# A change to a kernel

A Trainium2 kernel in raw Bass. Each change is traced through the code before it is run; then its result is given, and at the end why.

## The inputs

From the reference program:

~~~python
kernel_name = 'mk_xattn_ffn_d1_seqx_r4_7d4b97'
~~~

The reference program's inputs, by name, type and shape:

~~~text
x: float32 [4, 1024, 256]
ctx_1024: float32 [4, 77, 256]
mask_BxS2_bk0: bool [4, 77]
L0_xattn_Wq: float32 [256, 256]
L0_xattn_bq: float32 [256]
L0_xattn_Wk: float32 [256, 256]
L0_xattn_bk: float32 [256]
L0_xattn_Wv: float32 [256, 256]
L0_xattn_bv: float32 [256]
L0_xattn_Wo: float32 [256, 256]
L0_xattn_bo: float32 [256]
L0_ffn_Wr: float32 [256, 8]
L0_ffn_W1: float32 [8, 256, 1024]
L0_ffn_W2: float32 [8, 1024, 256]
~~~

## The kernel

This version passes the check below. Parts that the changes do not touch are left out, as marked.

~~~python
from contextlib import ExitStack
import numpy as np
import concourse.bass as bass
from concourse import mybir
from concourse.alu_op_type import AluOpType as ALU
F32 = mybir.dt.float32
BF16 = mybir.dt.bfloat16
I32 = mybir.dt.int32
U8 = mybir.dt.uint8
ACT = mybir.ActivationFunctionType
AX = mybir.AxisListType
P = 128
B, S, D = 4, 1024, 256
H = 16
DH = D // H
SK = 77
E, FF = 8, 1024
TOK = B * S
CAP = int(1.25 * TOK / E)
KD = D // P
HH = H // KD
HQ = HH // 2
TPG = 4
GT = TPG * P
NG = TOK // GT
GPB = S // GT
CH = -(-HH * SK // P)
PAD = (CH * P - HH * SK)
FC = FF // P
SC = CAP // P
MIN_TILES = 2
BANK = 512
ROW = D + 4
ROUNDS = ((0, 4), (4, 4), (8, 2))
MEAN, RSTD, GATE, TOKEN = D, D + 1, D + 2, D + 3
EPS = 1e-5
MASKED = -3.0e38
PE_MASKED = (3,)
FAR = 65536.0
GPI = 2
def wait(eng, sem, value):
    if isinstance(value, int) and value <= 0:
        return
    eng.wait_ge(sem, value)
class Stage:
    def __init__(self, pair, parity):
        self.pair, self.parity = pair, parity
    def count(self, per, more=0):
        if isinstance(self.pair, int):
            return per * (GPI * self.pair + self.parity) + more
        return self.pair * (GPI * per) + (per * self.parity + more)
    def turns(self, per, more=0):
        return self.pair * per + more
def pipeline(step):
    def at(g):
        return Stage(g // GPI, g % GPI) if 0 <= g < NG else None
    for g in range(-1, NG + 2):
        step(at(g + 1), at(g), at(g - 1), at(g - 2))
def experts(eng, step):
    step(Stage(0, 0), Stage(0, 1))
    step(Stage(0, 1), Stage(1, 0))
    with eng.Fori(1, E // GPI - 1) as pair:
        step(Stage(pair, 0), Stage(pair, 1))
        step(Stage(pair, 1), Stage(pair + 1, 0))
    step(Stage(E // GPI - 1, 0), Stage(E // GPI - 1, 1))
    step(Stage(E // GPI - 1, 1), None)
def windows_of(tiles):
    windows = -(-tiles * P // BANK)
    return tiles * P // windows, windows
def skipped_too(c, tiles):
    return 1 if c < tiles - 1 else SC - tiles + 1
def xattn_moe(nc, x, ctxT, mask, wqT, bq, wkT, bk, wvT, bv, woT, bo, wr, w1, w2, out):
    ctx = ExitStack()
    with ctx:
        def sb(name, shape, dt=F32):
            return ctx.enter_context(nc.sbuf_tensor(name, shape, dt))
        def sem(name):
            return ctx.enter_context(nc.semaphore(name))
        slots_dram = nc.dram_tensor("slot_rows", (E * CAP, ROW), F32, kind="Internal").ap()
        ident = sb("ident", [P, P])
        before = sb("before", [P, P], BF16)
        ones = sb("ones", [P, P], BF16)
        headmask = sb("headmask", [P, HH])
        zeros = sb("zeros", [P, ROW])
        token_no = sb("token_no", [P, TOK // P])
        rank = sb("rank", [P, TPG, E])
        neg_half = sb("neg_half", [P, TPG])
        wq_sb = sb("wq_sb", [P, KD, D])
        wk_sb = sb("wk_sb", [P, KD, D])
        wv_sb = sb("wv_sb", [P, KD, D])
        wo_sb = sb("wo_sb", [P, KD, D])
        wr_sb = sb("wr_sb", [P, KD, P])
        bq_sb = sb("bq_sb", [P, KD])
        bk_sb = sb("bk_sb", [P, KD])
        bv_sb = sb("bv_sb", [P, D])
        bo_sb = sb("bo_sb", [P, D])
        ctx_sb = sb("ctx_sb", [P, KD, B * SK])
        mask_u8 = sb("mask_u8", [P, B * SK], U8)
        mask_add = sb("mask_add", [P, B, SK])
        mask_row = sb("mask_row", [P, B, HQ * SK], BF16)
        x_sb = sb("x_sb", [P, TOK // P, D])
        kT = sb("kT", [P, KD, B * SK])
        kblk_mem = sb("kblk_mem", [P, B * KD * HH * SK])
        v_nat = sb("v_nat", [SK, B, D])
        vblk_mem = sb("vblk_mem", [P, B * KD * CH * P])
        v_now = sb("v_now", [P, KD * CH, P])
        xn = sb("xn", [P, TPG, D])
        xnT = sb("xnT", [P, KD, GT])
        qT = [sb(f"qT{i}", [P, KD, GT]) for i in range(GPI)]
        probs = [sb(f"probs{i}", [P, H * SK + PAD]) for i in range(2)]
        rowmax = sb("rowmax", [P, 2, H])
        sums = sb("sums", [P, TPG, H])
        rsum = sb("rsum", [P, TPG, H])
# ... lines 114 to 164 left out
        sc_ps = ctx.enter_context(nc.psum_tensor("sc_ps", [P, 4, 512], F32))
        pt = [ctx.enter_context(nc.psum_tensor(f"pt{i}", [P, 512], F32)) for i in range(2)]
        wk = [ctx.enter_context(nc.psum_tensor(f"wk{i}", [P, 512], F32)) for i in range(2)]
        scores = sc_ps[:, :, 0:HQ * SK].rearrange("p q (h k) -> p q h k", h=HQ)
        k_loaded = sem("k_loaded")
        v_loaded = sem("v_loaded")
        wq_loaded = sem("wq_loaded")
        w_attn_loaded = sem("w_attn_loaded")
        x_loaded = [sem(f"x_loaded{i}") for i in range(GPI)]
        v_placed = sem("v_placed")
# ... lines 175 to 180 left out
        y_sent = [sem(f"y_sent{i}") for i in range(GPI)]
        consts_set = sem("consts_set")
        consts_cut = sem("consts_cut")
        mask_ready = sem("mask_ready")
        kT_ps = sem("kT_ps")
        kT_ready = sem("kT_ready")
        kblk_ready = sem("kblk_ready")
        v_ps = sem("v_ps")
        v_nat_ready = sem("v_nat_ready")
        vblk_zeroed = sem("vblk_zeroed")
        v_now_ready = sem("v_now_ready")
# ... lines 192 to 200 left out
        q_ready = sem("q_ready")
# ... lines 202 to 237 left out
        base_ready = sem("base_ready")
        totals_ps = sem("totals_ps")
        tiles_step = sem("tiles_step")
        tiles_ready = sem("tiles_ready")
        t_slots_ready = sem("t_slots_ready")
        empty_ready = sem("empty_ready")
        dest_ready = sem("dest_ready")
        tT_slots_ps = sem("tT_slots_ps")
        tT_slots_ready = sem("tT_slots_ready")
        hidden_ps = sem("hidden_ps")
        hidden_ready = [sem(f"hidden_ready{i}") for i in range(2)]
        y_ps = sem("y_ps")
        y_ready = sem("y_ready")
        x_tiles = x.rearrange("b s d -> (b s) d").rearrange("(t p) d -> p t d", p=P)
        out_rows = out.rearrange("b s d -> (b s) d")
        out_tiles = out_rows.rearrange("(t p) d -> p t d", p=P)
        V_PARTS = KD * (HH + sum(1 for h in range(HH) if h * SK // P != ((h + 1) * SK - 1) // P))
        WQ_LOADS = 2
        ATTN_W_LOADS = 3
        K_LOADS = 3
        V_LOADS = 3
        def group(s, j=0, n=TPG):
            t = TPG * (GPI * s.pair + s.parity) + j
            return slice(t, t + n)
        def by_tiles(eng, e, body):
            if isinstance(e.pair, int):
                n = GPI * e.pair + e.parity
                cell = tiles_used[0:1, n:n + 1]
            else:
                cell = tiles_used[0:1, bass.ds(e.pair * GPI + e.parity, 1)]
            used = eng.value_load(cell, min_val=MIN_TILES, max_val=SC)
            for tiles in range(MIN_TILES, SC + 1):
                with eng.If(used == tiles):
                    body(tiles)
        block = ctx.enter_context(nc.Block())
        waits_passed = sem("waits_passed")
        def wait_alone(eng, sem, value):
            wait(eng, sem, value)
            if not isinstance(value, int):
                eng.sem_inc(waits_passed, 1)
        @block.sync
        def _(sp):
            def load_x(s):
                wait(sp, x_loaded[s.parity], s.turns(16))
                sp.dma_start(x_sb[:, group(s), :], x_tiles[:, group(s), :]).then_inc(x_loaded[s.parity], 16)
            sp.sem_inc(base_stored, 16)
            load_x(Stage(0, 0))
            sp.dma_start(wq_sb[:, :, :], wqT.rearrange("(k p) n -> p k n", p=P)).then_inc(wq_loaded, 16)
            sp.dma_start(bq_sb[:, :], bq[:, :]).then_inc(wq_loaded, 16)
            sp.dma_start(wo_sb[:, :, :], woT.rearrange("(k p) n -> p k n", p=P)).then_inc(w_attn_loaded, 16)
            sp.dma_start(bo_sb[:, :], bo.rearrange("(a n) -> a n", a=1).broadcast_to([P, D])).then_inc(w_attn_loaded, 16)
            sp.wait_ge(consts_set, 1)
            sp.dma_start(wr_sb[:, :, 0:E], wr.rearrange("(k p) e -> p k e", p=P)).then_inc(w_attn_loaded, 16)
            load_x(Stage(0, 1))
            for g in range(GPI, NG):
                load_x(Stage(g // GPI, g % GPI))
            sp.wait_ge(v_nat_ready, B // 2)
            sp.wait_ge(vblk_zeroed, 1)
            for h in range(HH):
                r = h * SK
                while r < (h + 1) * SK:
                    end = min((h + 1) * SK, (r // P + 1) * P)
                    for m in range(KD):
                        c, k0 = m * CH + r // P, r - h * SK
                        cols = (m * HH + h) * DH
                        sp.dma_start(vblk[r % P:r % P + end - r, :, c, h * DH:(h + 1) * DH],
                                     v_nat[k0:k0 + end - r, :, cols:cols + DH]).then_inc(v_placed, 16)
                    r = end
            sp.wait_ge(consts_set, 1)
            sp.dma_start(slots_dram.rearrange("(p s) r -> p s r", p=P),
                         zeros[:, None, :].broadcast_to([P, E * CAP // P, ROW])).then_inc(slots_zeroed, 16)
            def load_weights(e, number):
                sp.dma_start(w1_sb[e.parity], w1[number].rearrange("e (k p) f -> p (e k) f", p=P)).then_inc(w_loaded[e.parity], 16)
                sp.dma_start(w2_sb[e.parity], w2[number].rearrange("e (c p) d -> p (e c) d", p=P)).then_inc(w_loaded[e.parity], 16)
            def step(nxt, cur, prev, old):
                number = GPI * old.pair + old.parity if old and isinstance(old.pair, int) else None
                if number == NG - 3:
                    sp.wait_ge(v_now_ready, B)
                    load_weights(Stage(0, 0), slice(0, 1))
                if number == NG - 2:
                    sp.wait_ge(scores_ready, TOK // P)
                    load_weights(Stage(0, 1), slice(1, 2))
                if number == NG - 1:
                    for par in range(GPI):
                        sp.wait_ge(rows_sent[par], 16 * TOK // P // GPI)
                    for par in range(GPI):
                        load_slots(Stage(0, par))
                if old:
                    wait(sp, base_ready, old.count(1, 2))
                    sp.dma_start(out_tiles[:, group(old), :], base[:, :, :]).then_inc(base_stored, 16)
            def load_slots(e):
                if isinstance(e.pair, int):
                    n = (GPI * e.pair + e.parity) * CAP
                    src = slots_dram[n:n + CAP, :]
                else:
                    src = slots_dram[bass.ds(e.pair * (GPI * CAP) + e.parity * CAP, CAP), :]
                wait(sp, y_ready, e.count(SC, -SC))
                sp.dma_start(srow[e.parity], src.rearrange("(s p) r -> p s r", p=P)).then_inc(srow_loaded[e.parity], 16)
            pipeline(step)
            with sp.Fori(1, E // GPI) as pair:
                for par in range(GPI):
                    e = Stage(pair, par)
                    load_slots(e)
                    wait(sp, y_ps, e.count(SC, -SC))
                    load_weights(e, bass.ds(pair * GPI + par, 1))
            sp.wait_ge(base_stored, 16 * (NG + 1))
        @block.gpsimd
        def _(pool):
            pool.sem_inc(rows_free, GPI)
            pool.sem_inc(scales_ready, 1)
            pool.sem_inc(base_ready, 1)
            pool.memset(zeros[:, :], 0.0)
            pool.memset(wr_sb[:, :, :], 0.0).then_inc(consts_set, 1)
            pool.memset(ident[:, :], 1.0)
            pool.memset(before[:, :], 1.0)
            pool.memset(ones[:, :], 1.0)
            pool.memset(headmask[:, :], 1.0)
            pool.memset(taken[:, :], 0.0).then_inc(taken_ready, 1)
            for q in probs:
                pool.memset(q[:, H * SK:], 0.0)
            pool.memset(neg_half[:, :], -0.5)
            pool.memset(mask_row[:, :, :], 0.0).then_inc(consts_set, 1)
            pool.wait_ge(consts_set, 2)
            pool.affine_select(out=ident[:, :], in_=ident[:, :], compare_op=ALU.is_equal, fill=0.0,
                               base=0, pattern=[[-1, P]], channel_multiplier=1)
            pool.affine_select(out=before[:, :], in_=before[:, :], compare_op=ALU.is_gt, fill=0.0,
                               base=0, pattern=[[1, P]], channel_multiplier=-1)
            pool.iota(token_no[:, :], [[P, TOK // P]], base=1, channel_multiplier=1,
                      allow_small_or_imprecise_dtypes=True)
            pool.iota(rank[:, :, :], [[0, TPG], [-1, E]], base=E, channel_multiplier=0,
                      allow_small_or_imprecise_dtypes=True)
            pool.affine_select(out=headmask[:, :], in_=headmask[:, :], compare_op=ALU.is_ge, fill=0.0,
                               base=0, pattern=[[-DH, HH]], channel_multiplier=1).then_inc(consts_cut, 1)
            pool.wait_ge(consts_cut, 1)
            pool.affine_select(out=headmask[:, :], in_=headmask[:, :], compare_op=ALU.is_ge, fill=0.0,
                               base=DH - 1, pattern=[[DH, HH]], channel_multiplier=-1).then_inc(consts_cut, 1)
            def inverse_std(s, var, moments, y, yy, result, step, steps, mv):
                def then(k, ins):
                    ins.then_inc(step, 1)
                    (wait_alone if k == 4 else wait)(pool, step, s.count(steps, k))
                wait_alone(pool, moments, s.count(1, 1))
                then(1, pool.tensor_scalar(var[:, :], mv[:, :, 1], EPS, None, ALU.add))
                then(2, pool.tensor_tensor(y[:, :], var[:, :], neg_half[:, :], ALU.pow))
                then(3, pool.tensor_tensor(yy[:, :], y[:, :], y[:, :], ALU.mult))
                then(4, pool.tensor_tensor(yy[:, :], yy[:, :], var[:, :], ALU.mult))
                then(5, pool.tensor_scalar(yy[:, :], yy[:, :], -0.5, 1.5, ALU.mult, ALU.add))
                return pool.tensor_tensor(result, y[:, :], yy[:, :], ALU.mult)
            def rstd_first(s):
                wait(pool, xn_ready, s.count(1))
                inverse_std(s, var1, moments1, y1, yy1, rstd1[:, :], rstd1_step, 5, mv1).then_inc(rstd1_ready, 1)
            def spread_rsum(s):
                wait(pool, rsum_ready, s.count(1, 1))
                wait_alone(pool, rsumT_ps, s.count(KD))
                pool.tensor_copy(rsum_wide[:, :, :].rearrange("p t (h d) -> p t h d", h=H),
                                 rsum[:, :, :, None].broadcast_to([P, TPG, H, DH])).then_inc(rsum_wide_ready, 1)
            def add_output_bias(s):
                wait(pool, xn_ready, s.count(1, 1))
                pool.tensor_tensor(x_sb[:, group(s), :], x_sb[:, group(s), :],
                                   bo_sb[:, None, :].broadcast_to([P, TPG, D]), ALU.add).then_inc(xb_ready, 1)
            def second_rstd(s):
                r = rows[s.parity]
                inverse_std(s, var2, moments2, y2, yy2, rstd2[:, :], rstd2_step, 8, mv2).then_inc(rstd2_step, 1)
                wait_alone(pool, rstd2_step, s.count(8, 6))
                pool.tensor_copy(r[:, :, RSTD], rstd2[:, :]).then_inc(rstd2_step, 1)
                pool.tensor_copy(r[:, :, MEAN], mv2[:, :, 0]).then_inc(rstd2_step, 1)
            def base_scales(s):
                r = rows[s.parity]
                wait_alone(pool, base_ready, s.count(1, 1))
                pool.tensor_scalar(drop[:, :], keep[:, :], 1.0, None, ALU.subtract).then_inc(base_step, 1)
                pool.wait_ge(base_step, s.count(2, 1))
                pool.tensor_tensor(drs[:, :], drop[:, :], r[:, :, RSTD], ALU.mult).then_inc(base_step, 1)
                wait_alone(pool, base_step, s.count(2, 2))
                pool.tensor_scalar(scale_b[:, :], drs[:, :], -1.0, 1.0, ALU.mult, ALU.add)
                pool.tensor_tensor(shift_b[:, :], drs[:, :], r[:, :, MEAN], ALU.mult).then_inc(scales_ready, 1)
            def rows_without_expert(s):
                wait_alone(pool, scales_ready, s.count(1, 2))
                wait_alone(pool, base_stored, s.count(16, 16))
                for j in range(TPG):
                    last = pool.tensor_scalar(base[:, j, :], rows[s.parity][:, j, 0:D], scale_b[:, j:j + 1], shift_b[:, j:j + 1],
                                              ALU.mult, ALU.add)
                last.then_inc(base_ready, 1)
            def dispatch(s):
                wait_alone(pool, route_ready, s.count(1, 1))
                for j in range(TPG):
                    pool.indirect_dma_start(slots_dram, bass.IndirectOffsetOnAxis(ap=slot[s.parity][:, j:j + 1], axis=0),
                                            rows[s.parity][:, j, :], None, bounds_check=E * CAP - 1,
                                            oob_is_err=False).then_inc(rows_sent[s.parity], 16)
            def step(nxt, cur, prev, old):
                if prev and old is None:
# ... lines 427 to 431 left out
                if cur is None and nxt:
                    for b in range(B):
                        for m in range(KD):
                            if b == 0 and m == 0:
                                pool.wait_ge(kT_ready, KD)
                            pool.tensor_tensor(
                                kblk[:, b, m, :, :],
                                kT[:, m, b * SK:(b + 1) * SK][:, None, :].broadcast_to([P, HH, SK]),
                                headmask[:, :][:, :, None].broadcast_to([P, HH, SK]), ALU.mult).then_inc(kblk_ready, 1)
                    pool.memset(vblk_mem[:, :], 0.0).then_inc(vblk_zeroed, 1)
                    pool.wait_ge(w_attn_loaded, 16 * ATTN_W_LOADS)
                if nxt:
                    add_output_bias(nxt)
# ... lines 445 to 454 left out
            pool.wait_ge(base_stored, 16 * (NG + 1))
            def send_rows(e, following):
                for c in range(SC):
                    if c == 0:
                        wait(pool, dest_ready, e.count(1, 1))
                    wait_alone(pool, y_ready, e.count(SC, c + 1))
                    pool.indirect_dma_start(out_rows, bass.IndirectOffsetOnAxis(ap=dest[e.parity][:, c:c + 1], axis=0),
                                            y_sb[e.parity][:, c, :], None, bounds_check=TOK - 1,
                                            oob_is_err=False).then_inc(y_sent[e.parity], 16)
            experts(pool, send_rows)
            for par in range(GPI):
                pool.wait_ge(y_sent[par], 16 * SC * E // GPI)
        @block.scalar
        def _(act):
            act.dma_start(ctx_sb[:, :, :], ctxT.rearrange("(k p) n -> p k n", p=P)).then_inc(k_loaded, 16)
            act.dma_start(wk_sb[:, :, :], wkT.rearrange("(k p) n -> p k n", p=P)).then_inc(k_loaded, 16)
            act.dma_start(bk_sb[:, :], bk[:, :]).then_inc(k_loaded, 16)
            act.dma_start(wv_sb[:, :, :], wvT.rearrange("(k p) n -> p k n", p=P)).then_inc(v_loaded, 16)
            act.dma_start(bv_sb[:, :], bv.rearrange("(a n) -> a n", a=1).broadcast_to([P, D])).then_inc(v_loaded, 16)
            act.dma_start(mask_u8[:, :], mask.rearrange("(a b) k -> a (b k)", a=1).broadcast_to([P, B * SK])).then_inc(v_loaded, 16)
            def copy_xnT(s):
                for e in range(KD):
                    wait(act, xnT_ps, s.count(KD, e + 1))
                    act.copy(xnT[:, e, :], wk[e][:, :]).then_inc(xnT_ready, 1)
            def bias_queries(s):
                wait(act, wq_loaded, 16 * WQ_LOADS)
                for m in range(KD):
                    wait(act, q_ps, s.count(KD, m + 1))
                    act.activation(qT[s.parity][:, m, :], wk[m][:, :], ACT.Identity,
                                   bias=bq_sb[:, m:m + 1]).then_inc(q_ready, 1)
            def exponentials(s, j):
                wait(act, shifted, s.count(TPG, j + 1))
                act.activation(probs[j % 2][:, 0:H * SK], probs[j % 2][:, 0:H * SK], ACT.Exp).then_inc(probs_ready, 1)
            def copy_probsT(s, j, rounds=range(3)):
                for r in rounds:
                    c0, n = ROUNDS[r]
                    wait(act, probsT_ps, s.count(3 * TPG, 3 * j + r + 1))
                    act.copy(probsT[s.parity][:, c0:c0 + n, j * P:(j + 1) * P],
                             pt[r % 2][:, 0:n * P].rearrange("p (c q) -> p c q", c=n)).then_inc(probsT_ready, 1)
            def copy_attn(s, m):
                wait(act, attn_ps, s.count(KD, m + 1))
                wait(act, attnT_ready, s.count(KD, m - 1))
                act.copy(attnU[:, m, :], wk[0][:, :]).then_inc(attnU_ready, 1)
            def place_values(s):
                src = vblk[:, s.pair, :, :]
                wait(act, v_placed, 16 * V_PARTS)
                wait(act, attn_ps, s.count(KD))
                act.copy(v_now[:, :, :], src).then_inc(v_now_ready, 1)
            def copy_tT(s):
                for k in range(KD):
                    wait(act, tT_ps, s.count(KD, k + 1))
                    act.copy(tT[:, k, :], wk[k][:, :]).then_inc(tT_ready, 1)
# ... lines 507 to 542 left out
            def copy_tT_slots(e):
                wait(act, tT_slots_ps, e.count(3, 1))
                act.copy(tT_slots[:, 0, 0:4 * P], pt[0][:, :]).then_inc(tT_slots_ready, 1)
                wait(act, tT_slots_ps, e.count(3, 2))
                act.copy(tT_slots[:, 1, 0:4 * P], pt[1][:, :]).then_inc(tT_slots_ready, 1)
                wait(act, tT_slots_ps, e.count(3, 3))
                act.copy(tT_slots[:, :, 4 * P:5 * P],
                         pt[0][:, 0:KD * P].rearrange("p (k s) -> p k s", k=KD)).then_inc(tT_slots_ready, 1)
            copy_tT_slots(Stage(0, 0))
            act.wait_ge(tiles_ready, 1)
            def rectify_hidden(e, following):
                def rectify(tiles):
                    n, windows = windows_of(tiles)
                    for f in range(0, FC, 3 - windows):
                        part = windows * f
                        wait(act, hidden_ps, e.count(2 * FC, 2 // windows * (part + 1)))
                        act.activation(hidden[:, f, 0:n], sc_ps[:, part % 4, 0:n],
                                       ACT.Relu).then_inc(hidden_ready[0], 3 - windows)
                by_tiles(act, e, rectify)
                if following:
                    copy_tT_slots(following)
            experts(act, rectify_hidden)
        @block.vector
        def _(dve):
            def scale_keys():
                for m in range(KD):
                    dve.wait_ge(kT_ps, m + 1)
                    dve.tensor_scalar(kT[:, m, :], wk[m][:, 0:B * SK], bk_sb[:, m:m + 1], float(DH) ** -0.5,
                                      ALU.add, ALU.mult).then_inc(kT_ready, 1)
            def prepare_mask():
                dve.wait_ge(v_loaded, 16 * V_LOADS)
                dve.tensor_scalar(mask_add[:, :, :], mask_u8[:, :].rearrange("p (b k) -> p b k", b=B),
                                  MASKED, None, ALU.mult).then_inc(mask_ready, 1)
                dve.wait_ge(consts_set, 2)
                dve.tensor_scalar(mask_row[0:1, :, :].rearrange("p b (h k) -> p b h k", h=HQ),
                                  mask_u8[0:1, :].rearrange("p (b k) -> p b k", b=B)[:, :, None, :].broadcast_to([1, B, HQ, SK]),
                                  MASKED, None, ALU.mult).then_inc(mask_ready, 1)
                dve.wait_ge(mask_ready, 2)
            def bias_values():
                for i in range(B // 2):
                    dve.wait_ge(v_ps, i + 1)
                    dve.tensor_tensor(v_nat[:, 2 * i:2 * i + 2, :], pt[i][0:SK, :].rearrange("p (b n) -> p b n", b=2),
                                      bv_sb[0:SK, None, :].broadcast_to([SK, 2, D]), ALU.add).then_inc(v_nat_ready, 1)
            def first_moments(s):
                wait(dve, x_loaded[s.parity], s.turns(16, 16))
                wait(dve, moments1, s.count(1))
                for j in range(TPG):
                    last = dve.bn_stats(bn1[:, j, :], x_sb[:, group(s, j, 1), :].rearrange("p a d -> p (a d)"))
                last.then_inc(bn1_done, 1)
                wait_alone(dve, bn1_done, s.count(1, 1))
                for j in range(TPG):
                    last = dve.bn_aggr(mv1[:, j, :], bn1[:, j, :])
                last.then_inc(moments1, 1)
            def first_norm(s):
                wait(dve, rstd1_ready, s.count(1, 1))
                wait(dve, xnT_ps, s.count(KD))
                for j in range(TPG):
                    last = dve.tensor_scalar(xn[:, j:j + 1, :], x_sb[:, group(s, j, 1), :], mv1[:, j, 0:1], rstd1[:, j:j + 1],
                                             ALU.subtract, ALU.mult)
                last.then_inc(xn_ready, 1)
            def mask_scores(s, j):
                if j in PE_MASKED:
                    return
                add = mask_add[:, s.pair, :]
                wait(dve, scores_ready, s.count(TPG, j + 1))
                wait(dve, probsT_ps, s.count(3 * TPG, 3 * (j - 1)))
                wait(dve, sums_ready, s.count(TPG, j - 1))
                dve.tensor_tensor(by_head(j), scores, add[:, None, None, :].broadcast_to([P, 4, HQ, SK]),
                                  ALU.add).then_inc(scores_read, 1)
                wait(dve, scores_read, s.count(TPG, j + 1))
            def by_head(j):
                return probs[j % 2][:, 0:H * SK].rearrange("p (q h k) -> p q h k", q=4, h=HQ)
            def shift_scores(s, j):
                m = rowmax[:, j % 2, :]
                if j in PE_MASKED:
                    src = scores
                    wait(dve, scores_ready, s.count(TPG, j + 1))
# ... lines 620 to 624 left out
                wait(dve, rowmax_ready, s.count(TPG, j + 1))
                dve.tensor_tensor(by_head(j), src, m.rearrange("p (q h) -> p q h", q=4)[:, :, :, None].broadcast_to([P, 4, HQ, SK]),
                                  ALU.subtract).then_inc(shifted, 1)
                if j in PE_MASKED:
                    wait(dve, shifted, s.count(TPG, j + 1))
                    dve.sem_inc(scores_read, 1)
            def sum_probs(s, j):
                wait(dve, probs_ready, s.count(TPG, j + 1))
                if j == 0:
                    wait(dve, rsum_ready, s.count(1))
                dve.tensor_reduce(sums[:, j, :], probs[j % 2][:, 0:H * SK].rearrange("p (h k) -> p h k", h=H),
                                  AX.X, ALU.add).then_inc(sums_ready, 1)
            def invert_sums(s):
                wait(dve, sums_ready, s.count(TPG, TPG))
                wait(dve, rsum_wide_ready, s.count(1))
                dve.reciprocal(rsum[:, :, :], sums[:, :, :]).then_inc(rsum_ready, 1)
            def normalise_attn(s, m):
                wait(dve, attnU_ready, s.count(KD, m + 1))
                wait(dve, rsumT_ps, s.count(KD, m + 1))
                wait(dve, proj_ps, s.count(2))
                dve.tensor_tensor(attnT[:, m, :], attnU[:, m, :], pt[1 - m][:, :], ALU.mult).then_inc(attnT_ready, 1)
            def add_residual(s):
                r = rows[s.parity]
                wait(dve, xb_ready, s.count(1, 1))
                wait(dve, rows_free, s.count(1, 1))
                wait(dve, base_ready, s.count(1))
                for h in range(2):
                    wait(dve, proj_ps, s.count(2, h + 1))
                    dve.tensor_tensor(r[:, 2 * h:2 * h + 2, 0:D], wk[h][:, :].rearrange("p (t d) -> p t d", t=2),
                                      x_sb[:, group(s, 2 * h, 2), :], ALU.add).then_inc(x1_ready, 1)
            def second_moments(s):
                r = rows[s.parity]
                wait(dve, x1_ready, s.count(2, 2))
                wait(dve, t_ready, s.count(1))
                for j in range(TPG):
                    last = dve.bn_stats(bn2[:, j, :], r[:, j, 0:D])
                last.then_inc(bn2_done, 1)
                wait_alone(dve, bn2_done, s.count(1, 1))
                for j in range(TPG):
                    last = dve.bn_aggr(mv2[:, j, :], bn2[:, j, :])
                last.then_inc(moments2, 1)
            def second_norm(s):
                r = rows[s.parity]
                wait(dve, rstd2_step, s.count(8, 8))
                wait(dve, tT_ps, s.count(KD))
                for j in range(TPG):
                    last = dve.tensor_scalar(t_sb[:, j, :], r[:, j, 0:D], r[:, j, MEAN:MEAN + 1], r[:, j, RSTD:RSTD + 1],
                                             ALU.subtract, ALU.mult)
                last.then_inc(t_ready, 1)
            def choose(s):
                def then(k, ins):
                    ins.then_inc(choice_step, 1)
                    dve.wait_ge(choice_step, s.count(3, k))
                logits = wk[1][:, :].rearrange("p (t c) -> p t c", t=TPG)[:, :, 0:E]
                wait(dve, logits_ps, s.count(1, 1))
                then(1, dve.tensor_reduce(lmax[:, :], logits, AX.X, ALU.max))
                dve.tensor_tensor(lsh[:, :, :], logits, lmax[:, :, None].broadcast_to([P, TPG, E]),
                                  ALU.subtract).then_inc(lsh_ready, 1)
                dve.wait_ge(lsh_ready, s.count(1, 1))
                then(2, dve.scalar_tensor_tensor(cand[:, :, :], lsh[:, :, :], 0.0, rank[:, :, :], ALU.is_equal, ALU.mult))
                then(3, dve.tensor_reduce(cmax[:, :], cand[:, :, :], AX.X, ALU.max))
                dve.tensor_tensor(onehot[:, :, :], cand[:, :, :], cmax[:, :, None].broadcast_to([P, TPG, E]),
                                  ALU.is_equal).then_inc(onehot_ready, 1)
            def place(s):
                def then(k, ins):
                    ins.then_inc(place_step, 1)
                    dve.wait_ge(place_step, s.count(3, k))
# ... lines 692 to 699 left out
                then(1, dve.tensor_scalar(first[:, :], cmax[:, :], float(-CAP), float(E * CAP), ALU.mult, ALU.add))
                dve.tensor_tensor(taken[:, :], taken[:, :], group_taken[:, :], ALU.add).then_inc(taken_ready, 1)
                dve.reciprocal(pmax[:, :], esum[:, :])
                then(2, dve.tensor_reduce(pos[:, :], posm[:, :, :], AX.X, ALU.add))
# ... lines 704 to 754 left out
            def normalise_slots(e):
                r = srow[e.parity]
                wait(dve, srow_loaded[e.parity], e.turns(16, 16))
                wait(dve, tT_slots_ps, e.count(3))
                for c in range(SC):
                    last = dve.tensor_scalar(t_slots[:, c, :], r[:, c, 0:D], r[:, c, MEAN:MEAN + 1], r[:, c, RSTD:RSTD + 1],
                                             ALU.subtract, ALU.mult)
                last.then_inc(t_slots_ready, 1)
            def destinations(e):
                r = srow[e.parity]
                wait(dve, y_sent[e.parity], e.turns(16 * SC))
                wait(dve, dest_ready, e.count(1))
                dve.tensor_scalar(empty[:, :], r[:, :, TOKEN], 0.0, FAR, ALU.is_equal, ALU.mult).then_inc(empty_ready, 1)
                dve.wait_ge(empty_ready, e.count(1, 1))
                dve.scalar_tensor_tensor(dest[e.parity][:, :], r[:, :, TOKEN], -1.0, empty[:, :],
                                         ALU.add, ALU.add).then_inc(dest_ready, 1)
            dve.wait_ge(totals_ps, 1)
            tiles_before = None
            for i, full in enumerate(range(MIN_TILES, SC)):
                result = tiles_used if full == SC - 1 else tiles_f[i % 2]
                if i == 0:
                    last = dve.tensor_scalar(result[:, :], wk[0][:, 0:E], float(full * P), float(MIN_TILES), ALU.is_gt, ALU.add)
                else:
                    dve.wait_ge(tiles_step, i)
                    last = dve.scalar_tensor_tensor(result[:, :], wk[0][:, 0:E], float(full * P), tiles_before[:, :],
                                                    ALU.is_gt, ALU.add)
                last.then_inc(tiles_ready if full == SC - 1 else tiles_step, 1)
                tiles_before = result
            dve.wait_ge(tiles_ready, 1)
            normalise_slots(Stage(0, 0))
            def expert_step(e, following):
                def rectify_and_weigh(tiles):
                    n, windows = windows_of(tiles)
                    for f in range(2 - windows, FC, 3 - windows):
# ... lines 789 to 791 left out
                        wait(dve, hidden_ps, e.count(2 * FC, 2 // windows * (part + 1)))
                        dve.tensor_scalar(hidden[:, f, (windows - 1) * n:windows * n], sc_ps[:, part % 4, 0:n],
                                          0.0, None, ALU.max).then_inc(hidden_ready[1], 3 - windows)
                    destinations(e)
                    for c in range(tiles):
                        wait(dve, y_ps, e.count(SC, c + 1))
                        dve.scalar_tensor_tensor(y_sb[e.parity][:, c, :], wk[(SC * e.parity + c) % 2][:, 0:D],
                                                 srow[e.parity][:, c, GATE:GATE + 1], srow[e.parity][:, c, 0:D],
                                                 ALU.mult, ALU.add).then_inc(y_ready, skipped_too(c, tiles))
                by_tiles(dve, e, rectify_and_weigh)
            experts(dve, expert_step)
        @block.tensor
        def _(pe):
            pe.wait_ge(k_loaded, 16 * K_LOADS)
            for m in range(KD):
                for k in range(KD):
                    last = pe.matmul(wk[m][:, 0:B * SK], wk_sb[:, k, m * P:(m + 1) * P], ctx_sb[:, k, :],
                                     start=(k == 0), stop=(k == KD - 1))
                last.then_inc(kT_ps, 1)
            pe.wait_ge(consts_cut, 2)
            pe.wait_ge(kT_ready, KD)
            def values(first):
                pe.wait_ge(v_loaded, 16 * V_LOADS)
                for b in range(first, first + 2):
                    for k in range(KD):
                        last = pe.matmul(pt[b // 2][0:SK, (b % 2) * D:(b % 2 + 1) * D], ctx_sb[:, k, b * SK:(b + 1) * SK],
                                         wv_sb[:, k, :], start=(k == 0), stop=(k == KD - 1))
                    if b % 2:
                        last.then_inc(v_ps, 1)
            def transpose_xn(s):
                wait(pe, xn_ready, s.count(1, 1))
                wait(pe, x1_ready, s.count(2, -2))
                wait(pe, q_ready, s.count(KD))
                for k in range(KD):
                    for j in range(TPG):
                        last = pe.transpose(wk[k][:, j * P:(j + 1) * P], xn[:, j, k * P:(k + 1) * P], ident[:, :])
                    last.then_inc(xnT_ps, 1)
            def queries(s):
                wait(pe, wq_loaded, 16 * WQ_LOADS)
                wait(pe, xnT_ready, s.count(KD, KD))
                for m in range(KD):
                    for k in range(KD):
                        last = pe.matmul(wk[m][:, :], wq_sb[:, k, m * P:(m + 1) * P], xnT[:, k, :],
                                         start=(k == 0), stop=(k == KD - 1))
                    last.then_inc(q_ps, 1)
            def score(s, j):
                if j == 0:
                    wait(pe, q_ready, s.count(KD, KD))
                mrow, krow = mask_row[:, s.pair, :], kflat[:, s.pair, :, :]
                wait(pe, scores_read, s.count(TPG, j))
                if j == PE_MASKED[0]:
                    wait(pe, mask_ready, 2)
                for q in range(4):
                    m, c = q // 2, (q % 2) * HQ * SK
                    if j in PE_MASKED:
                        pe.matmul(sc_ps[:, q, 0:HQ * SK], ones[:, :], mrow, start=True, stop=False)
                    last = pe.matmul(sc_ps[:, q, 0:HQ * SK], qT[s.parity][:, m, j * P:(j + 1) * P],
                                     krow[:, m, c:c + HQ * SK], start=j not in PE_MASKED, stop=True)
                last.then_inc(scores_ready, 1)
            def transpose_probs(s, j, rounds=range(3)):
                wait(pe, probs_ready, s.count(TPG, j + 1))
                if j == 1 and 0 in rounds:
                    wait(pe, attnT_ready, s.count(KD))
                for r in rounds:
                    c0, n = ROUNDS[r]
                    wait(pe, probsT_ready, s.count(3 * TPG, 3 * j + (1 if r == 2 else 0)))
                    for i in range(n):
                        m, c = (c0 + i) // CH, (c0 + i) % CH
                        at = m * HH * SK + c * P
                        last = pe.transpose(pt[r % 2][:, i * P:(i + 1) * P], probs[j % 2][:, at:at + P], ident[:, :])
                    last.then_inc(probsT_ps, 1)
            def transpose_rsum(s, running):
                wait(pe, rsum_wide_ready, s.count(1, 1))
                wait(pe, probsT_ready, s.count(3 * TPG, 3 * TPG + (3 if running else 0)))
                for m in range(KD):
                    for j in range(TPG):
                        last = pe.transpose(pt[1 - m][:, j * P:(j + 1) * P], rsum_wide[:, j, m * P:(m + 1) * P], ident[:, :])
                    last.then_inc(rsumT_ps, 1)
# ... lines 870 to 882 left out
            def project(s, halves=range(2)):
                wait(pe, attnT_ready, s.count(KD, KD))
                for h in halves:
                    if h == 1:
                        wait(pe, posm_ready, s.count(1))
                    for j in range(2):
                        for m in range(KD):
                            last = pe.matmul(wk[h][:, j * D:(j + 1) * D], attnT[:, m, (2 * h + j) * P:(2 * h + j + 1) * P],
                                             wo_sb[:, m, :], start=(m == 0), stop=(m == KD - 1))
                    last.then_inc(proj_ps, 1)
            def transpose_t(s, following):
                wait(pe, t_ready, s.count(1, 1))
                if following:
                    wait(pe, attnU_ready, s.count(KD, KD + 1))
                for k in range(KD):
                    for j in range(TPG):
                        last = pe.transpose(wk[k][:, j * P:(j + 1) * P], t_sb[:, j, k * P:(k + 1) * P], ident[:, :])
                    last.then_inc(tT_ps, 1)
            def router_logits(s):
                wait(pe, tT_ready, s.count(KD, KD))
                for k in range(KD):
                    last = pe.matmul(wk[1][:, :], wr_sb[:, k, :], tT[:, k, :], start=(k == 0), stop=(k == KD - 1))
                last.then_inc(lgT_ps, 1)
            def transpose_logits(s):
                wait(pe, lgT_ready, s.count(1, 1))
                for j in range(TPG):
                    last = pe.transpose(wk[1][:, j * P:(j + 1) * P], lgT[:, j * P:(j + 1) * P], ident[:, :])
                last.then_inc(logits_ps, 1)
            def count_before(s):
                wait(pe, onehot_ready, s.count(1, 1))
                wait(pe, taken_ready, s.count(1, 1))
                dst = wk[1][:, 0:TPG * E]
                pe.matmul(dst, before[:, :], onehot[:, :, :], start=True, stop=False)
                for j in range(TPG):
                    pe.matmul(wk[1][:, j * E:(j + 1) * E], ones[:, :], taken[:, :], start=False, stop=False)
                for j in range(1, TPG):
                    for i in range(j):
                        last = pe.matmul(wk[1][:, j * E:(j + 1) * E], ones[:, :], onehot[:, i, :], start=False,
                                         stop=(j == TPG - 1 and i == j - 1))
                last.then_inc(prefix_ps, 1)
            def step(nxt, cur, prev, old):
# ... lines 924 to 929 left out
                if prev:
                    weigh_values(prev, 0, cur is not None)
                if cur:
                    score(cur, 1)
                if cur and prev is None:
                    pe.wait_ge(v_nat_ready, B // 2)
                    pe.wait_ge(w_attn_loaded, 16 * ATTN_W_LOADS)
                if old:
                    transpose_t(old, prev is not None)
                if cur:
                    transpose_probs(cur, 0, (0, 1))
# ... lines 941 to 972 left out
            def transpose_slots(e):
                wait(pe, t_slots_ready, e.count(1, 1))
                wait(pe, tT_slots_ready, e.count(3))
                for k in range(KD):
                    for c in range(4):
                        last = pe.transpose(pt[k][:, c * P:(c + 1) * P], t_slots[:, c, k * P:(k + 1) * P], ident[:, :])
                    last.then_inc(tT_slots_ps, 1)
            def transpose_last_slots(e):
                wait(pe, tT_slots_ready, e.count(3, 1))
                for k in range(KD):
                    last = pe.transpose(pt[0][:, k * P:(k + 1) * P], t_slots[:, 4, k * P:(k + 1) * P], ident[:, :])
                last.then_inc(tT_slots_ps, 1)
            pe.wait_ge(taken_ready, NG + 1)
            pe.wait_ge(x1_ready, 2 * NG)
            pe.matmul(wk[0][:, 0:E], ones[:, :], taken[:, :], start=True, stop=True).then_inc(totals_ps, 1)
            transpose_slots(Stage(0, 0))
            transpose_last_slots(Stage(0, 0))
            pe.wait_ge(tiles_ready, 1)
            def expert_step(e, following):
                def products(tiles):
# ... lines 993 to 1004 left out
                    for half in range(2):
                        wait(pe, hidden_ready[half], e.count(FC, FC))
                    for c in range(tiles):
                        wait(pe, y_ready, e.count(SC, c - 1))
# ... lines 1009 to 1018 left out
def kernel(x, ctx_1024, mask_BxS2_bk0, L0_xattn_Wq, L0_xattn_bq, L0_xattn_Wk, L0_xattn_bk, L0_xattn_Wv, L0_xattn_bv,
# ... lines 1020 to 1034 left out
    args = [nc.dram_tensor(name, a.shape, mybir.dt.from_np(a.dtype), kind="ExternalInput").ap() for name, a in arrays.items()]
    args.append(nc.dram_tensor("out_x", (B, S, D), F32, kind="ExternalOutput").ap())
# ... lines 1037 to 1040 left out
~~~

## The check

Each version is built for the chip and then run in the instruction-level simulator with its race detector on. The run must end, and the outputs must be finite and agree with the reference within bounds. A version can fail by a data race, a semaphore race, a deadlock, NaN or inf, wrong values, a read of memory that it has not written, or a refusal by the build. The simulator fills memory that was never written with NaN and refuses most reads of bytes that still belong to an earlier tile. The race detector takes semaphore waits and drains, with what follows from them, as order. Queue order serves between TensorE's matmuls and transposes, except in the row-tile case below; on another engine it does not order a compute instruction's write after an earlier compute instruction's read, whatever the distance. It also counts as data races, when nothing orders them, two engines on one PSUM bank and 32-partition quadrant, reads included; two matmuls from different row tiles of one tiling mode into one bank and quadrant; and two Pool instructions in which different Q7 cores both read or both write the same 16 partitions, the cores being counted from each operand's start partition. A wait on an engine's compute instruction covers its earlier compute instructions. Most reads of SBUF or PSUM bytes last written under another tensor's name are refused, padding included.

## Change 1, to the kernel above

~~~diff
--- before.py
+++ after.py
@@ -36,6 +36,7 @@
 EPS = 1e-5
 MASKED = -3.0e38
 PE_MASKED = (3,)
+ROW_TILE = 32
 FAR = 65536.0
 GPI = 2
 def wait(eng, sem, value):
@@ -80,6 +81,7 @@
         ident = sb("ident", [P, P])
         before = sb("before", [P, P], BF16)
         ones = sb("ones", [P, P], BF16)
+        tile_heads = sb("tile_heads", [P, P], BF16)
         headmask = sb("headmask", [P, HH])
         zeros = sb("zeros", [P, ROW])
         token_no = sb("token_no", [P, TOK // P])
@@ -355,8 +357,7 @@
             pool.memset(taken[:, :], 0.0).then_inc(taken_ready, 1)
             for q in probs:
                 pool.memset(q[:, H * SK:], 0.0)
-            pool.memset(neg_half[:, :], -0.5)
-            pool.memset(mask_row[:, :, :], 0.0).then_inc(consts_set, 1)
+            pool.memset(neg_half[:, :], -0.5).then_inc(consts_set, 1)
             pool.wait_ge(consts_set, 2)
             pool.affine_select(out=ident[:, :], in_=ident[:, :], compare_op=ALU.is_equal, fill=0.0,
                                base=0, pattern=[[-1, P]], channel_multiplier=1)
@@ -570,14 +571,18 @@
                     dve.tensor_scalar(kT[:, m, :], wk[m][:, 0:B * SK], bk_sb[:, m:m + 1], float(DH) ** -0.5,
                                       ALU.add, ALU.mult).then_inc(kT_ready, 1)
             def prepare_mask():
+                dve.memset(tile_heads[:, :], 0.0).then_inc(mask_ready, 1)
+                dve.wait_ge(mask_ready, 1)
+                for row in range(0, P, ROW_TILE):
+                    last = dve.memset(tile_heads[row:row + 1, :], 1.0)
+                last.then_inc(mask_ready, 1)
                 dve.wait_ge(v_loaded, 16 * V_LOADS)
                 dve.tensor_scalar(mask_add[:, :, :], mask_u8[:, :].rearrange("p (b k) -> p b k", b=B),
                                   MASKED, None, ALU.mult).then_inc(mask_ready, 1)
-                dve.wait_ge(consts_set, 2)
-                dve.tensor_scalar(mask_row[0:1, :, :].rearrange("p b (h k) -> p b h k", h=HQ),
-                                  mask_u8[0:1, :].rearrange("p (b k) -> p b k", b=B)[:, :, None, :].broadcast_to([1, B, HQ, SK]),
+                dve.tensor_scalar(mask_row[:, :, :].rearrange("p b (h k) -> p b h k", h=HQ),
+                                  mask_u8[:, :].rearrange("p (b k) -> p b k", b=B)[:, :, None, :].broadcast_to([P, B, HQ, SK]),
                                   MASKED, None, ALU.mult).then_inc(mask_ready, 1)
-                dve.wait_ge(mask_ready, 2)
+                dve.wait_ge(mask_ready, 4)
             def bias_values():
                 for i in range(B // 2):
                     dve.wait_ge(v_ps, i + 1)
@@ -840,13 +845,20 @@
                 mrow, krow = mask_row[:, s.pair, :], kflat[:, s.pair, :, :]
                 wait(pe, scores_read, s.count(TPG, j))
                 if j == PE_MASKED[0]:
-                    wait(pe, mask_ready, 2)
-                for q in range(4):
-                    m, c = q // 2, (q % 2) * HQ * SK
-                    if j in PE_MASKED:
-                        pe.matmul(sc_ps[:, q, 0:HQ * SK], ones[:, :], mrow, start=True, stop=False)
-                    last = pe.matmul(sc_ps[:, q, 0:HQ * SK], qT[s.parity][:, m, j * P:(j + 1) * P],
-                                     krow[:, m, c:c + HQ * SK], start=j not in PE_MASKED, stop=True)
+                    wait(pe, mask_ready, 4)
+                two = 2 * SK
+                for turn in range(2):
+                    for q in range(4):
+                        m, c = q // 2, q % 2
+                        half = (turn + m) % 2
+                        r = (2 * c + half) * ROW_TILE
+                        rows_of = slice(r, r + ROW_TILE)
+                        dst = sc_ps[:, q, half * two:(half + 1) * two]
+                        if j in PE_MASKED:
+                            pe.matmul(dst, tile_heads[rows_of, :], mrow[rows_of, 0:two], start=True, stop=False)
+                        last = pe.matmul(dst, qT[s.parity][rows_of, m, j * P:(j + 1) * P],
+                                         krow[rows_of, m, (2 * c + half) * two:(2 * c + half + 1) * two],
+                                         start=j not in PE_MASKED, stop=True)
                 last.then_inc(scores_ready, 1)
             def transpose_probs(s, j, rounds=range(3)):
                 wait(pe, probs_ready, s.count(TPG, j + 1))
~~~

### Trace

1. The hunks, in diff order.
- `ROW_TILE = 32`: a constant.
- `tile_heads`: a new SBUF tensor, [128,128] bf16, 256 bytes per partition.
- Pool: the `mask_row` memset goes. The second `consts_set` increment moves to the `neg_half` memset.
- `prepare_mask`: a zero memset of `tile_heads`, four one-row memsets, a full-partition `mask_row` write, no `consts_set` wait, and `mask_ready` ending at 4 instead of 2.
- `score`: the `mask_ready` wait becomes 4. The four matmuls over 128 rows become eight over 32 rows, each writing 154 columns of one `sc_ps` bank. For j=3, eight 32-row mask matmuls join them.

2. `consts_set`. The increments are now on the `wr_sb` memset and the `neg_half` memset, so the total is still 2. The Pool's own `pool.wait_ge(consts_set, 2)` and the SP's `wait_ge(consts_set, 1)` are still reached. The memsets of `ident`, `before`, `ones`, `headmask`, `taken` and the `probs` padding come before `neg_half` on Pool, so the wait covers them. Nothing is left waiting for a third increment.

3. Does the DVE lose order with the removed `dve.wait_ge(consts_set, 2)`? That wait ordered the DVE after the Pool's `mask_row` memset, which is gone. Among the other early Pool writes that the DVE meets later are `rank` and `taken`. First use of either lies far behind `rstd1_ready` in `first_norm`; that increment sits on a Pool instruction issued after both, and a wait on an engine's compute instruction covers its earlier compute instructions. The DVE writes `probs` only in columns 0 to H*SK, while the Pool fills from H*SK up. This closes on `wait(dve, rstd1_ready, s.count(1, 1))`.

4. `prepare_mask` by hand. The zero memset raises `mask_ready` to 1, and the DVE waits for 1 before the ones. Rows 0, 32, 64, 96 are then set; these are disjoint, and each starts at a quadrant boundary. The last raises it to 2. `mask_add` makes 3, `mask_row` 4. All increments come from the DVE in order, and no consumer waits on a value between 1 and 4, so no wait can be met by different increments.

5. Is `mask_row` fully written before it is read? The output is `mask_row[:, :, :]` over 128 partitions, B=4 and HQ*SK=308 columns. The input is `mask_u8`, which the ACT DMA broadcasts to all P partitions and `v_loaded` at 48 covers. The PE reads after `wait(pe, mask_ready, 4)` at the first j=3. That wait is passed once and the values never change. All 128 partitions of `tile_heads` are also written before that wait. bf16 into SBUF is allowed from VectorE.

6. `score` arithmetic. DH=16, HH=8, so two heads fill 32 partitions. Trips, as (q, half, r, output columns):
- turn 0: (0, 0, 0, 0:154), (1, 0, 64, 0:154), (2, 1, 32, 154:308), (3, 1, 96, 154:308);
- turn 1: (0, 1, 32, 154:308), (1, 1, 96, 154:308), (2, 0, 0, 0:154), (3, 0, 64, 0:154).
For q=1, half=0 the keys are columns (2+0)*154 = 308:462, heads 4 and 5, which live on partitions 64 to 95, exactly r=64. `headmask` zeroes every other partition of those columns, so dropping the other 96 rows loses only zeros. All eight (q, half) pairs appear once. The values agree.

7. The mask matmul. On a 32-row slice only row r of `tile_heads` is one, so the product is `mrow[r, :]` once, not 32 times. The mask repeats per head, so `mrow[..., 0:two]` serves both halves. The mask sets `start=True` and the keys add with `start=False`.

8. Does the second turn's `start` damage the first half? The Trainium skill's PSUM page says `first_mm` clears bits over the whole bank in the quadrants written, but not data. Bank 0's first group is finished in issue order before turn 1 starts, so with that order its data would stay. The numbers come out right only if the two groups are kept apart in time.

9. Is anything keeping them apart? `sc_ps` is [P, 4, 512] in fp32, so each q is one 2 KiB bank. Bank 0 is written by `dst = sc_ps[:, 0, 0:154]` from rows 0:32 and then by `sc_ps[:, 0, 154:308]` from rows 32:64. Both outputs span partitions 0 to 127, hence all four quadrants. Both use 32-row tiles of one mode. The same holds for bank 1 (rows 64, then 96), bank 2 (32, then 0) and bank 3 (96, then 64). The turn ordering spreads neighbouring matmuls over four banks, but each bank still receives two row tiles.

10. Could something order the pair transitively? Between bank 0's two writes the queue holds q1 (rows 64), q2 (rows 32) and q3 (rows 96). Row tile 32 carries q2 of turn 0 and then q0 of turn 1, so those two share a tile. But the first write, on tile 0, is tied to that q2 only by queue order across row tiles, which does not serve as order here. No semaphore increment occurs until `last.then_inc(scores_ready, 1)` after all eight, and no PE wait stands between the turns: the only waits, on `q_ready`, `scores_read` and `mask_ready`, precede both loops. The Trainium skill's PSUM page says different row tiles cannot access one bank at the same time and leaves the synchronisation to software. Its TensorE page does say matmuls start and complete in program order, yet it also describes different row groups running concurrently, starting about 4 ns apart, so ordered completion does not separate the accesses. Disjoint columns do not help, since the rule is by bank and quadrant. The pair is unordered, a PSUM conflict.

11. Remaining places. Between successive j, `wait(pe, scores_read, s.count(TPG, j))` orders the next tile's writes after the DVE read. `scores_ready` sits on the last matmul and covers the earlier ones. Operands start at 0, 32, 64 and 96 in both lhsT and rhs, so row positions match. The 256 added bytes are small; the total cannot be formed from the printed lines. Parts of `step`, `weigh_values`, `shift_scores` and `place` are left out, but `score(cur, 1)` is printed, and the missing lines cannot insert waits inside `score`.

12. Weighing. The values, semaphore counts and initialisation hold. The fault is in every call of `score`, from the first group's j=0, and depends on no schedule: bank 0 gets row tile 0 in turn 0 and row tile 32 in turn 1, with nothing between them that counts as order. The forecast is a data race on a `sc_ps` bank at the first score tile. The residual doubt is whether three matmuls in between satisfy the detector.

Verdict before the run: it fails with a data race (chance of passing: 13 in 100).

### Result

The version failed with a data race.

~~~text
PsumBankConflict: PSUM bank conflict (core 0): PE WRITE(sc_ps) and the earlier PE WRITE(sc_ps) both use PSUM bank 0, partitions 0-31, and nothing orders them: the earlier instruction is PE instruction #25 and engine PE is only synchronized with PE instructions through #20. PSUM collision: two Tensor Engine matmuls from different row tiles (stationary operands at SBUF partitions 0 and 32, tiling mode 32x128) write the same PSUM bank quadrant (partitions 0-127 and 0-127) without ordering. The PE array runs different row tiles of one tiling mode concurrently; on trn2 this is NRT error 1004 (PSUM_COLLISION) at 4 or more fp32 columns per matmul and silently wrong sums at 1-2 columns.
Prior Instruction I-4004 :  PE Matmult wait:S[q_ready]>=2 out=[dt.float32@sc_ps_set:[[2048, 128], [1, 154]]] in=[dt.float32@kblk_mem_set:[[4928, 32], [1, 154]], dt.float32@qT0_set:[[1024, 32], [1, 128]]] start_tensor_calc=True stop_tensor_calc=True tile_size=(32, 128) tile_position=(0, 0) 
Current Instruction I-4008 :  PE Matmult out=[dt.float32@sc_ps_set+154:[[2048, 128], [1, 154]]] in=[dt.float32@kblk_mem_set+157850:[[4928, 32], [1, 154]], dt.float32@qT0_set+32768:[[1024, 32], [1, 128]]] start_tensor_calc=True stop_tensor_calc=True tile_size=(32, 128) tile_position=(32, 0) 
~~~

## Trying a fix

Steps 9 and 10 found it: I-4004 (rows 0, columns 0:154) and I-4008 (rows 32, columns 154:308) both write `sc_ps` bank 0 with no wait between. The repair tried here orders turn 1 after turn 0's matmuls; one PE wait between turns covers all four banks.

~~~diff
--- before.py
+++ after.py
@@ -202,4 +202,5 @@
         q_ps = sem("q_ps")
         q_ready = sem("q_ready")
+        turn_done = sem("turn_done")
         scores_ready = sem("scores_ready")
         scores_read = sem("scores_read")
@@ -860,4 +861,7 @@
                                          krow[rows_of, m, (2 * c + half) * two:(2 * c + half + 1) * two],
                                          start=j not in PE_MASKED, stop=True)
+                    if turn == 0:
+                        last.then_inc(turn_done, 1)
+                        wait(pe, turn_done, s.count(TPG, j + 1))
                 last.then_inc(scores_ready, 1)
             def transpose_probs(s, j, rounds=range(3)):
~~~

The increment sits on turn 0's q=3 matmul and covers the earlier three, so every bank's second row tile follows a completed first. Each (group, j) raises `turn_done` once, matching `s.count(TPG, j + 1)`, and only PE uses it. Within a turn the four tiles have separate banks; across j, `scores_read` orders them. The extra semaphore is a small risk, and a later fault in the masked path could still show, but its arithmetic holds. Chance of passing: 87 in 100.

The patched version passed the check.

The run confirms the patch under the check; the patched version was not run on a chip. It cures the fault: turn 1 starts only after turn 0's matmuls complete, and the 32-row tiles stay. It gives up overlap between the turns, and bank 0's second write waits for the other three banks too. No other printed place shows the slip. The mask hunks passed only together with the rest, so none is proven alone.

## Why change 1 failed

The deciding rule is that queue order does not serve across row tiles of one tiling mode on one bank and quadrant. It comes from the check's text; the Trainium skill's PSUM page states it for the chip too. Before the change each score matmul used all 128 rows, so queue order protected the bank.

On a chip, whether these two writes, with three matmuls between them, would meet in time was not measured.

The trace in hindsight. Steps 9 and 10 decided it, and they hold.

Step 5 is false at "That wait is passed once": `wait(pe, mask_ready, 4)` stands in `score` under `j == PE_MASKED[0]` and runs once per group, eight times, since NG = 4096 / 512 = 8. Nothing depends on it.

The doubt in step 12, whether three intervening matmuls satisfy the detector, is settled: they do not. The first run did not test the statement there that values, counts and initialisation hold, because the race was reported first. The patched version passed with those lines unchanged, so the run bears it out. Step 11 named left-out lines but did not rest the verdict on them.

To carry over. When a matmul is split into 32-row tiles, list for each PSUM bank and quadrant every row tile that writes it. Two row tiles of one tiling mode in one bank and quadrant need a semaphore wait or a drain between them, whatever their columns and however many matmuls lie between.
